# Moving the adjacency-to-mask conversion from the GpSimd queue to the Vector queue, with a new schedule for it

A Trainium2 kernel in raw Bass, reviewed for correctness before it was run.

## The reference

~~~python
import numpy as np
import jax
import jax.numpy as jnp
def _softmax(x, axis=-1):
    return jax.nn.softmax(x, axis=axis)
def _gelu(x):
    return jax.nn.gelu(x, approximate=True)
def _silu(x):
    return jax.nn.silu(x)
def _sigmoid(x):
    return jax.nn.sigmoid(x)
def _layernorm(x, axis=-1, eps=1e-05):
    m = jnp.mean(x, axis=axis, keepdims=True)
    v = jnp.var(x, axis=axis, keepdims=True)
    return (x - m) / jnp.sqrt(v + eps)
def _scatter_add(tgt, idx, src, axis=0):
    return tgt.at[idx].add(src)
def _segment_sum(src, seg, n):
    return jax.ops.segment_sum(src, seg, n)
kernel_name = 'mk_adj_preln_d1_adj_r2_42ec4a'
def setup_inputs(seed: int=0):
    np.random.seed(seed)
    _w = jnp.asarray
    def _rec_inputs():
        import jax
        import jax.numpy as jnp
        _gk = jax.random.key(seed)
        x = -0.001003 + 1 * jax.random.normal(jax.random.fold_in(_gk, 1), (6144, 128), jnp.float32)
        _a = jax.random.bernoulli(jax.random.fold_in(_gk, 2), 0.000651042, (6144, 6144))
        adj = _a.astype(jnp.int32)
        return (x, adj)
    x, adj = _rec_inputs()
    def _L0_gnn_setup():
        import jax, jax.numpy as jnp
        import numpy as np
        M = 6144
        N = 6144
        D = 128
        TEMPERATURE = 0.07
        NEG_PAD = jnp.float32(-2 ** 32 + 1)
        key = jax.random.key(seed)
        k1, k2, k3, k4 = jax.random.split(key, 4)
        xx_anchor = jax.random.normal(k1, (M, D), dtype=jnp.float32)
        inp = jax.random.normal(k2, (N, D), dtype=jnp.float32)
        adj = (jax.random.uniform(k3, (M, N)) < 0.002).astype(jnp.int32)
        limit = jnp.sqrt(6.0 / (D + D)).astype(jnp.float32)
        weight = jax.random.uniform(k4, (D, D), minval=-limit, maxval=limit, dtype=jnp.float32)
        return {'xx_anchor': xx_anchor, 'input': inp, 'adj': adj, 'weight': weight}
    _L0_gnn_all = _L0_gnn_setup()
    _L0_gnn_in = {k: v for k, v in _L0_gnn_all.items() if k in ('input', 'weight')}
    del _L0_gnn_all
    return {'x': x, 'adj': adj, 'L0_gnn_input': _L0_gnn_in['input'], 'L0_gnn_weight': _L0_gnn_in['weight']}
def reference(x, adj, L0_gnn_input, L0_gnn_weight):
    import jax
    import jax.numpy as jnp
    def _L0_gnn_ref(xx_anchor, input, adj, weight):
        import jax, jax.numpy as jnp
        import numpy as np
        M = 6144
        N = 6144
        D = 128
        TEMPERATURE = 0.07
        NEG_PAD = jnp.float32(-2 ** 32 + 1)
        anchor_adj = jnp.einsum('md,de,ne->mn', xx_anchor, weight, input)
        scores = jnp.where(adj > 0, anchor_adj, NEG_PAD)
        atten = jax.nn.softmax(scores / TEMPERATURE, axis=1)
        return atten @ input
    h = jnp.maximum(_layernorm(x, axis=-1), 0.0)
    x = x + _L0_gnn_ref(h, L0_gnn_input, adj, L0_gnn_weight)
    return x
_drawn_inputs = setup_inputs
def setup_inputs(seed=0):
    import zlib
    import numpy as np
    out = dict(_drawn_inputs(seed))
    spreads = {}
    factors = {}
    for name, (base, spread) in spreads.items():
        noise = np.random.default_rng([zlib.crc32(name.encode()), seed]).standard_normal(out[name].shape)
        drawn = base * np.exp(spread * noise) if base else spread * noise
        out[name] = jnp.asarray(drawn.astype(out[name].dtype))
    for name, factor in factors.items():
        out[name] = (out[name] * factor).astype(out[name].dtype)
    return out
~~~

## The kernel before

This version passed the check below.

~~~python
import concourse.bass as bass
from concourse import mybir
from contextlib import ExitStack
def gnn_masked_attention_kernel(
    nc: bass.Bass,
    x: bass.AP,
    adj: bass.AP,
    nodes: bass.AP,
    weight: bass.AP,
    out: bass.AP,
):
    fp32 = mybir.dt.float32
    fp32r = mybir.dt.float32r
    bf16 = mybir.dt.bfloat16
    fp16 = mybir.dt.float16
    int32 = mybir.dt.int32
    ALU = mybir.AluOpType
    ACT = mybir.ActivationFunctionType
    AX = mybir.AxisListType
    M, D = x.shape
    N = nodes.shape[0]
    P = 128
    TILES = M // P
    BLOCKS = N // P
    TURN = 512
    TURNS = N // TURN
    PER_TURN = TURN // P
    SCORE = 1024
    SCORES = N // SCORE
    CONV = 2048
    CONVS = N // CONV
    PER_CONV = CONV // SCORE
    PER_EXP = SCORE // TURN
    PARTS = 4
    PART = BLOCKS // PARTS
    PART_TURNS = TURNS // PARTS
    EXPONENT = 0xFF << 23
    NODES_TOP = 14
    LEAST_FIELD = 16
    EPS = 1e-5
    SMALL = 2.0 ** -64
    EXP_SCALE = 2.0 ** 64 / 0.07
    LOWEST = -3.0e38
    AHEAD = 2
    BANKS = 3
    S_AT = {0: 1, 2: 2, 3: 3, 5: 4, 6: 5}
    H_AT = 4
    E_EARLY = (0, 1)
    E_LATE = {1: 2, 3: 3, 5: 4, 7: 5}
    adj_v = adj.rearrange("(t p) n -> t p n", p=P)
    x_v = x.rearrange("(t p) d -> t p d", p=P)
    out_v = out.rearrange("(t p) d -> t p d", p=P)
    nodes_v = nodes.rearrange("(b p) d -> p b d", p=P)
    ctx = ExitStack()
    with ctx:
        def sb(name, shape, dt):
            return ctx.enter_context(nc.sbuf_tensor(name, shape, dt))
        def pb(name, shape, dt):
            return ctx.enter_context(nc.psum_tensor(name, shape, dt))
        def sem(name):
            return ctx.enter_context(nc.semaphore(name))
        yT_hi = sb("yT_hi", [P, N], fp32r)
        yT_lo = sb("yT_lo", [P, N], fp32r)
        v = sb("v", [P, BLOCKS, 2, D], fp16)
        nodes_raw = sb("nodes_raw", [P, BLOCKS, D], fp32)
        probs = sb("probs", [P, 2, N], fp32)
        adj_i = sb("adj_i", [P, CONVS, CONV], int32)
        absent = sb("absent", [P, CONVS, CONV], bf16)
        pT_hi = sb("pT_hi", [P, BANKS, TURN], fp16)
        pT_lo = sb("pT_lo", [P, BANKS, TURN], fp16)
        hT = sb("hT", [P, 2, P], fp32)
        hT_hi = sb("hT_hi", [P, 2, P], fp32r)
        hT_lo = sb("hT_lo", [P, 2, P], fp32r)
        h = sb("h", [P, 2, D], fp32)
        x_ln = sb("x_ln", [P, 2, D], fp32)
        x_res = sb("x_res", [P, 2, D], fp32)
        fin_a = sb("fin_a", [P, 2, D], fp32)
        fin = sb("fin", [P, 2, D], fp32)
        ident = sb("ident", [P, P], fp32)
        w = sb("w", [P, D], fp32)
        wT = sb("wT", [P, D], fp32)
        minus_half = sb("minus_half", [P, 1], fp32)
        stats = sb("stats", [P, 2, 6], fp32)
        mean_var = sb("mean_var", [P, 2, 2], fp32)
        var_eps = sb("var_eps", [P, 2, 1], fp32)
        rstd = sb("rstd", [P, 2, 1], fp32)
        chunk_max = sb("chunk_max", [P, 2, SCORES], fp32)
        row_max = sb("row_max", [P, 2, 1], fp32)
        neg_max = sb("neg_max", [P, 2, 1], fp32)
        chunk_sum = sb("chunk_sum", [P, 2, SCORES], fp32)
        row_sum = sb("row_sum", [P, 2, 1], fp32)
        recip = sb("recip", [P, 2, 1], fp32)
        inv_sum = sb("inv_sum", [P, 2, 1], fp32)
        part_max = sb("part_max", [P, PARTS], fp32)
        nodes_max = sb("nodes_max", [P, 1], fp32)
        nodes_top = sb("nodes_top", [P, 1], fp32)
        field = sb("field", [P, 1], int32)
        down = sb("down", [P, 1], int32)
        scale_bits = sb("scale_bits", [P, 1], int32)
        unscale_bits = sb("unscale_bits", [P, 1], int32)
        scale = scale_bits[:, :].bitcast(fp32)
        unscale = unscale_bits[:, :].bitcast(fp32)
        nodesT = probs[:, 1, 0:2 * TURN].rearrange("p (s n) -> p s n", s=2)
        ps_s = [pb(f"ps_s{i}", [P, SCORE], fp32) for i in range(2)]
        ps_t = [pb(f"ps_t{i}", [P, TURN], fp32) for i in range(BANKS)]
        ps_o = pb("ps_o", [P, 512], fp32)
        w_in = sem("w_in")
        nodes_in = [sem(f"nodes_in{i}") for i in range(PARTS)]
        x_ln_in = [sem(f"x_ln_in{i}") for i in range(2)]
        x_res_in = [sem(f"x_res_in{i}") for i in range(2)]
        adj_in = [sem(f"adj_in{i}") for i in range(CONVS)]
        stored = [sem(f"stored{i}") for i in range(2)]
        ident_zero = sem("ident_zero")
        ident_done = sem("ident_done")
        half_done = sem("half_done")
        absent_done = sem("absent_done")
        stats_done = sem("stats_done")
        aggr_done = sem("aggr_done")
        var_done = sem("var_done")
        rstd_done = sem("rstd_done")
        h_done = sem("h_done")
        h_turned = sem("h_turned")
        hT_hi_done = sem("hT_hi_done")
        hT_lo_done = sem("hT_lo_done")
        turned = sem("turned")
        w_turned = sem("w_turned")
        wT_done = sem("wT_done")
        nodes_turned = sem("nodes_turned")
        nodesT_done = sem("nodesT_done")
        part_max_done = sem("part_max_done")
        nodes_max_done = sem("nodes_max_done")
        nodes_top_done = sem("nodes_top_done")
        scale_steps = sem("scale_steps")
        turn_freed = sem("turn_freed")
        y_made = sem("y_made")
        y_hi_done = sem("y_hi_done")
        y_lo_done = sem("y_lo_done")
        v_hi_done = sem("v_hi_done")
        v_lo_done = sem("v_lo_done")
        scores_made = sem("scores_made")
        taken = sem("taken")
        max_done = sem("max_done")
        neg_max_done = sem("neg_max_done")
        exp_done = sem("exp_done")
        pT_hi_done = sem("pT_hi_done")
        pv_done = sem("pv_done")
        sum_done = sem("sum_done")
        recip_done = sem("recip_done")
        inv_done = sem("inv_done")
        fin_a_done = sem("fin_a_done")
        fin_done = sem("fin_done")
        pool_waited = sem("pool_waited")
        dve_waited = sem("dve_waited")
        def turn_no(t, k):
            return t * TURNS + k
        nodes_bank = ps_t[0:2]
        y_bank = [ps_t[2], ps_o]
        H_PLACE = 1 + sum(k < H_AT for k in S_AT)
        ROUND = SCORES + 1
        def score_no(u, j):
            return u * ROUND + (2 + SCORES - ROUND + j + (j >= H_PLACE))
        def h_no(u):
            return u * ROUND + (2 + SCORES - 2 * ROUND + H_PLACE)
        def score_area(u_par, j):
            return ps_s[(u_par * ROUND + 2 + SCORES - ROUND + j + (j >= H_PLACE)) % 2]
        def h_area(u_par):
            return ps_s[(u_par * ROUND + 2 + SCORES + H_PLACE) % 2]
        def steps(eng, step):
            for t in range(3):
                step(t, t % 2, t)
            with eng.Fori(3, TILES - 4, 2) as i:
                step(i, 1, None)
                step(i + 1, 0, None)
            for t in range(TILES - 3, TILES):
                step(t, t % 2, t)
        def loads(u, s):
            return u * 8 + (16 - 8 * s)
        def has(at, ahead):
            return at is None or at + ahead < TILES
        block = ctx.enter_context(nc.Block())
        @block.sync
        def _(sp):
            sp.dma_start(w[:, :], weight).then_inc(w_in, 16)
            for t in range(2):
                sp.dma_start(x_ln[:, t, :], x_v[t]).then_inc(x_ln_in[t], 16)
            for i in range(PARTS):
                blocks = slice(i * PART, (i + 1) * PART)
                sp.dma_start(nodes_raw[:, blocks, :], nodes_v[:, blocks, :]).then_inc(nodes_in[i], 16)
                if i != 1:
                    c = max(i - 1, 0)
                    sp.dma_start(adj_i[:, c, :], adj_v[0][:, c * CONV:(c + 1) * CONV]).then_inc(adj_in[c], 16)
            sp.dma_start(x_res[:, 0, :], x_v[0]).then_inc(x_res_in[0], 16)
            sp.wait_ge(h_done, 1)
            sp.dma_start(x_ln[:, 0, :], x_v[2]).then_inc(x_ln_in[0], 16)
            for c in range(CONVS):
                sp.wait_ge(absent_done, c + 1)
                sp.dma_start(adj_i[:, c, :], adj_v[1][:, c * CONV:(c + 1) * CONV]).then_inc(adj_in[c], 16)
            def step(t, par, at):
                if has(at, 3):
                    sp.wait_ge(h_done, t + 2)
                    s = (par + 3) % 2
                    sp.dma_start(x_ln[:, s, :], x_v[t + 3]).then_inc(x_ln_in[s], 16)
                if has(at, 2):
                    for c in range(CONVS):
                        sp.wait_ge(absent_done, t * CONVS + (CONVS + c + 1))
                        sp.dma_start(adj_i[:, c, :], adj_v[t + 2][:, c * CONV:(c + 1) * CONV])\
                            .then_inc(adj_in[c], 16)
                if has(at, 1):
                    if at != 0:
                        sp.wait_ge(fin_done, t)
                    s = (par + 1) % 2
                    sp.dma_start(x_res[:, s, :], x_v[t + 1]).then_inc(x_res_in[s], 16)
            steps(sp, step)
        @block.gpsimd
        def _(pool):
            nc.gpsimd.memset(ident[:, :], 0.0).then_inc(ident_zero, 1)
            nc.gpsimd.memset(minus_half[:, :], -0.5).then_inc(half_done, 1)
            pool.wait_ge(ident_zero, 1)
            nc.gpsimd.affine_select(out=ident[:, :], in_=ident[:, :], compare_op=ALU.not_equal, fill=1.0,
                                    base=0, pattern=[[-1, P]], channel_multiplier=1).then_inc(ident_done, 1)
            pool.wait_ge(half_done, 1)
            def make_h(u, s, free):
                pool.wait_ge(aggr_done, u + 1)
                pool.sem_inc(pool_waited, 1)
                nc.gpsimd.tensor_scalar(var_eps[:, s, :], mean_var[:, s, 1:2], EPS, None, ALU.add)\
                    .then_inc(var_done, 1)
                pool.wait_ge(var_done, u + 1)
                nc.gpsimd.tensor_tensor(rstd[:, s, :], var_eps[:, s, :], minus_half[:, :], ALU.pow)\
                    .then_inc(rstd_done, 1)
                pool.wait_ge(rstd_done, u + 1)
                if free:
                    pool.wait_ge(h_turned, u - 1)
                pool.sem_inc(pool_waited, 1)
                nc.gpsimd.tensor_scalar(h[:, s, :], x_ln[:, s, :], mean_var[:, s, 0:1], rstd[:, s, :],
                                        ALU.subtract, ALU.mult).then_inc(h_done, 1)
            def convert(u, c, free, at=None):
                pool.wait_ge(adj_in[c], u * 16 + 16)
                if free:
                    last = PER_CONV * (c + 1) - 1
                    pool.wait_ge(taken, 2 + last + 1 if at == 0 else score_no(u - 1, last) + 1)
                pool.sem_inc(pool_waited, 1)
                nc.gpsimd.tensor_scalar(absent[:, c, :], adj_i[:, c, :], 0.0, None, ALU.is_le)\
                    .then_inc(absent_done, 1)
            make_h(0, 0, False)
            make_h(1, 1, False)
            for c in range(CONVS):
                convert(0, c, False)
            pool.wait_ge(nodes_max_done, 1)
            nc.gpsimd.partition_all_reduce(nodes_top[:, :], nodes_max[:, :], P, bass.bass_isa.ReduceOp.max)\
                .then_inc(nodes_top_done, 1)
            def step(t, par, at):
                if has(at, 1):
                    for c in range(CONVS):
                        convert(t + 1, c, True, at)
                if has(at, 2):
                    make_h(t + 2, par, True)
            steps(pool, step)
        @block.scalar
        def _(act):
            def split_h(u, s, free):
                act.wait_ge(taken, h_no(u) + 1 if free else u + 1)
                if free:
                    act.wait_ge(scores_made, u * SCORES - SCORES)
                nc.scalar.activation(hT_hi[:, s, :], hT[:, s, :], ACT.Copy).then_inc(hT_hi_done, 1)
            def exp(u, s, c):
                act.wait_ge(neg_max_done, u + 1)
                part = probs[:, s, c * SCORE:(c + 1) * SCORE]
                nc.scalar.activation(part, part, ACT.Exp, bias=neg_max[:, s, :], scale=EXP_SCALE,
                                     accum_out=chunk_sum[:, s, c:c + 1]).then_inc(exp_done, 1)
            def v_hi(i):
                if i == 0:
                    act.wait_ge(scale_steps, 4)
                blocks = slice(i * PART, (i + 1) * PART)
                nc.scalar.activation(v[:, blocks, 0, :], nodes_raw[:, blocks, :], ACT.Copy, scale=scale)\
                    .then_inc(v_hi_done, 1)
            for k in range(TURNS + 1):
                if k < TURNS:
                    act.wait_ge(nodes_turned, k + 1)
                    if k >= 2:
                        act.wait_ge(y_made, k - 1)
                    nc.scalar.activation(nodesT[:, k % 2, :], nodes_bank[k % 2][:, :], ACT.Copy)\
                        .then_inc(nodesT_done, 1)
                if k >= 1:
                    act.wait_ge(y_made, k)
                    nc.scalar.activation(yT_hi[:, (k - 1) * TURN:k * TURN], y_bank[(k - 1) % 2][:, :], ACT.Copy)\
                        .then_inc(y_hi_done, 1)
                if k == 1:
                    for u in range(2):
                        split_h(u, u, False)
            for i in range(2):
                v_hi(i)
            for c in E_EARLY:
                exp(0, 0, c)
            def step(t, par, at):
                for k in range(TURNS):
                    act.wait_ge(turned, turn_no(t, k) + 1)
                    if k >= BANKS or at != 0:
                        act.wait_ge(pv_done, t * TURNS + (k + 1 - BANKS))
                    nc.scalar.activation(pT_hi[:, k % BANKS, :], ps_t[k % BANKS][:, :], ACT.Copy)\
                        .then_inc(pT_hi_done, 1)
                    if k in E_LATE:
                        exp(t, par, E_LATE[k])
                    if at == 0 and k in (2, 6):
                        v_hi(2 + k // 6)
                    if k == H_AT + 1 and has(at, 2):
                        split_h(t + 2, par, True)
                    if k == H_AT + 2 and at != 0:
                        act.wait_ge(fin_done, t)
                        act.dma_start(out_v[t - 1], fin[:, 1 - par, :]).then_inc(stored[1 - par], 16)
                if has(at, 1):
                    for c in E_EARLY:
                        exp(t + 1, 1 - par, c)
            steps(act, step)
            act.wait_ge(fin_done, TILES)
            last = (TILES - 1) % 2
            act.dma_start(out_v[TILES - 1], fin[:, last, :]).then_inc(stored[last], 16)
            for s in range(2):
                act.wait_ge(stored[s], 16 * (TILES // 2))
        @block.vector
        def _(dve):
            def x_stats(u, s):
                dve.wait_ge(x_ln_in[s], loads(u, s))
                nc.vector.bn_stats(stats[:, s, :], x_ln[:, s, :]).then_inc(stats_done, 1)
                dve.wait_ge(stats_done, u + 1)
                dve.sem_inc(dve_waited, 1)
                nc.vector.bn_aggr(mean_var[:, s, :], stats[:, s, :]).then_inc(aggr_done, 1)
            def relu_h(u, s, area):
                dve.wait_ge(h_turned, u + 1)
                nc.vector.tensor_scalar(hT[:, s, :], area[:, 0:P], 0.0, SMALL, ALU.max, ALU.mult)\
                    .then_inc(taken, 1)
            def lo_h(u, s):
                dve.wait_ge(hT_hi_done, u + 1)
                nc.vector.tensor_tensor(hT_lo[:, s, :], hT[:, s, :], hT_hi[:, s, :].bitcast(fp32), ALU.subtract)\
                    .then_inc(hT_lo_done, 1)
            def mask(u, s, j, area):
                dve.wait_ge(absent_done, u * CONVS + (j // PER_CONV + 1))
                dve.wait_ge(scores_made, u * SCORES + (j + 1))
                dve.sem_inc(dve_waited, 1)
                c, part = j // PER_CONV, j % PER_CONV
                nc.vector.tensor_tensor_reduce(
                    out=probs[:, s, j * SCORE:(j + 1) * SCORE],
                    in0=area[:, :], in1=absent[:, c, part * SCORE:(part + 1) * SCORE],
                    scale=1.0, scalar=LOWEST, op0=ALU.subtract, op1=ALU.max,
                    accum_out=chunk_max[:, s, j:j + 1]).then_inc(taken, 1)
            def find_max(u, s, chunks):
                dve.wait_ge(taken, chunks)
                nc.vector.tensor_reduce(row_max[:, s, :], chunk_max[:, s, :], AX.X, ALU.max).then_inc(max_done, 1)
            def negate_max(u, s):
                dve.wait_ge(max_done, u + 1)
                nc.vector.tensor_scalar(neg_max[:, s, :], row_max[:, s, :], -EXP_SCALE, None, ALU.mult)\
                    .then_inc(neg_max_done, 1)
            def invert_sum(u, s):
                dve.wait_ge(exp_done, u * SCORES + SCORES)
                nc.vector.reduce_sum(row_sum[:, s, :], chunk_sum[:, s, :], AX.X).then_inc(sum_done, 1)
                dve.wait_ge(sum_done, u + 1)
                nc.vector.reciprocal(recip[:, s, :], row_sum[:, s, :]).then_inc(recip_done, 1)
                dve.wait_ge(recip_done, u + 1)
                nc.vector.tensor_scalar(inv_sum[:, s, :], recip[:, s, :], unscale, None, ALU.mult)\
                    .then_inc(inv_done, 1)
            def finish(u, s, free):
                dve.wait_ge(inv_done, u + 1)
                dve.wait_ge(x_res_in[s], loads(u, s))
                dve.wait_ge(pv_done, u * TURNS + TURNS)
                nc.vector.scalar_tensor_tensor(out=fin_a[:, s, :], in0=ps_o[:, 0:D], scalar=inv_sum[:, s, :],
                                               in1=x_res[:, s, :], op0=ALU.mult, op1=ALU.add)\
                    .then_inc(fin_a_done, 1)
                dve.wait_ge(fin_a_done, u + 1)
                if free:
                    dve.wait_ge(stored[s], loads(u - 2, s))
                nc.vector.scalar_tensor_tensor(out=fin[:, s, :], in0=ps_o[:, D:2 * D], scalar=inv_sum[:, s, :],
                                               in1=fin_a[:, s, :], op0=ALU.mult, op1=ALU.add)\
                    .then_inc(fin_done, 1)
            def y_lo(k):
                dve.wait_ge(y_hi_done, k + 1)
                cols = slice(k * TURN, (k + 1) * TURN)
                nc.vector.tensor_tensor(yT_lo[:, cols], y_bank[k % 2][:, :], yT_hi[:, cols].bitcast(fp32),
                                        ALU.subtract).then_inc(y_lo_done, 1)
            def v_lo(i):
                dve.wait_ge(v_hi_done, i + 1)
                dve.wait_ge(scale_steps, 4)
                blocks = slice(i * PART, (i + 1) * PART)
                nc.vector.scalar_tensor_tensor(out=v[:, blocks, 1, :], in0=nodes_raw[:, blocks, :], scalar=scale,
                                               in1=v[:, blocks, 0, :], op0=ALU.mult, op1=ALU.subtract)\
                    .then_inc(v_lo_done, 1)
            def nodes_scale():
                dve.wait_ge(nodes_top_done, 1)
                nc.vector.tensor_scalar(field[:, :], nodes_top[:, :].bitcast(int32), EXPONENT, None,
                                        ALU.bitwise_and).then_inc(scale_steps, 1)
                dve.wait_ge(scale_steps, 1)
                nc.vector.tensor_scalar(down[:, :], field[:, :], float(LEAST_FIELD << 23),
                                        float((2 * 127 + NODES_TOP) << 23), ALU.max, ALU.subtract)\
                    .then_inc(scale_steps, 1)
                nc.vector.tensor_scalar(unscale_bits[:, :], field[:, :], float(LEAST_FIELD << 23),
                                        float(NODES_TOP << 23), ALU.max, ALU.subtract).then_inc(scale_steps, 1)
                dve.wait_ge(scale_steps, 3)
                nc.vector.tensor_scalar(scale_bits[:, :], down[:, :], -1.0, None, ALU.mult)\
                    .then_inc(scale_steps, 1)
            dve.wait_ge(w_turned, 1)
            nc.vector.tensor_copy(wT[:, :], ps_o[:, 0:D]).then_inc(wT_done, 1)
            x_stats(0, 0)
            x_stats(1, 1)
            def find_part_max(i):
                dve.wait_ge(nodes_in[i], 16)
                nc.vector.tensor_reduce(part_max[:, i:i + 1], nodes_raw[:, i * PART:(i + 1) * PART, :], AX.XY,
                                        ALU.max, apply_absolute_value=True).then_inc(part_max_done, 1)
            find_part_max(0)
            for u in range(2):
                relu_h(u, u, ps_s[u])
            for k in range(TURNS):
                y_lo(k)
                if k == 1:
                    for u in range(2):
                        lo_h(u, u)
                if k in (2, 3, 5):
                    find_part_max({2: 1, 3: 2, 5: 3}[k])
                if k == 6:
                    dve.wait_ge(part_max_done, PARTS)
                    nc.vector.reduce_max(nodes_max[:, :], part_max[:, :], AX.X).then_inc(nodes_max_done, 1)
                if k == 8:
                    nodes_scale()
                if k >= 4 and k % 2 == 0:
                    mask(0, 0, k // 2 - 2, ps_s[k // 2 % 2])
            mask(0, 0, SCORES - 2, ps_s[(SCORES - 2) % 2])
            mask(0, 0, SCORES - 1, ps_s[(SCORES - 1) % 2])
            find_max(0, 0, 2 + SCORES)
            negate_max(0, 0)
            v_lo(0)
            def step(t, par, at):
                nxt = 1 - par
                if at != 0:
                    finish(t - 1, nxt, at is None or at > 2)
                if at == 0:
                    mask(1, 1, 0, score_area(1, 0))
                for k in range(TURNS):
                    dve.wait_ge(pT_hi_done, t * TURNS + (k + 1))
                    nc.vector.tensor_tensor(pT_lo[:, k % BANKS, :], ps_t[k % BANKS][:, :],
                                            pT_hi[:, k % BANKS, :], ALU.subtract)\
                        .then_inc(turn_freed, 1)
                    if k >= 2 and S_AT.get(k - 2) == SCORES - 1 and has(at, 1):
                        find_max(t + 1, nxt, score_no(t + 1, SCORES - 1) + 1)
                    if k >= 3 and S_AT.get(k - 3) == SCORES - 1 and has(at, 1):
                        negate_max(t + 1, nxt)
                    if k - 1 in S_AT and has(at, 1):
                        j = S_AT[k - 1]
                        mask(t + 1, nxt, j, score_area(nxt, j))
                    if at == 0 and k in (2, 5, 8):
                        v_lo(1 + k // 3)
                    if k == 1 and has(at, 2):
                        x_stats(t + 2, par)
                    if k == H_AT + 1:
                        if has(at, 2):
                            relu_h(t + 2, par, h_area(par))
                        elif has(at, 1):
                            nc.vector.memset(hT[:, par, 0:1], 0.0).then_inc(taken, 1)
                    if k == H_AT + 5 and has(at, 2):
                        lo_h(t + 2, par)
                    if k == TURNS - 1:
                        invert_sum(t, par)
                if has(at, 2):
                    mask(t + 2, par, 0, score_area(par, 0))
            steps(dve, step)
            finish(TILES - 1, (TILES - 1) % 2, True)
        @block.tensor
        def _(pe):
            def turn_h(u, s, area):
                pe.wait_ge(h_done, u + 1)
                nc.tensor.transpose(area[:, 0:P], h[:, s, :], ident[:, :]).then_inc(h_turned, 1)
            def scores(s, j, area):
                for part, ys in ((hT_hi, (yT_hi, yT_lo)), (hT_lo, (yT_hi,))):
                    for q in range(SCORE // 512):
                        cols = slice(j * SCORE + q * 512, j * SCORE + (q + 1) * 512)
                        for n, y in enumerate(ys):
                            last = nc.tensor.matmul(area[:, q * 512:(q + 1) * 512], part[:, s, :], y[:, cols],
                                                    start=(part is hT_hi and n == 0), stop=(part is hT_lo))
                last.then_inc(scores_made, 1)
            def turn(t, s, k):
                for b in range(PER_TURN):
                    col = k * TURN + b * P
                    last = nc.tensor.transpose(ps_t[k % BANKS][:, b * P:(b + 1) * P], probs[:, s, col:col + P],
                                               ident[:, :])
                last.then_inc(turned, 1)
            def product(k):
                for b in range(PER_TURN):
                    blk = k * PER_TURN + b
                    end = blk == BLOCKS - 1
                    nc.tensor.matmul(ps_o[:, 0:2 * D], pT_hi[:, k % BANKS, b * P:(b + 1) * P],
                                     v[:, blk, :, :].rearrange("p s d -> p (s d)"),
                                     start=(blk == 0), stop=end, skip_group_check=True)
                    last = nc.tensor.matmul(ps_o[:, 0:D], pT_lo[:, k % BANKS, b * P:(b + 1) * P], v[:, blk, 0, :],
                                            start=False, stop=end, skip_group_check=True)
                last.then_inc(pv_done, 1)
            pe.wait_ge(ident_done, 1)
            pe.wait_ge(w_in, 16)
            nc.tensor.transpose(ps_o[:, 0:D], w[:, :], ident[:, :]).then_inc(w_turned, 1)
            for k in range(TURNS + 2):
                if k < TURNS:
                    if k % PART_TURNS == 0:
                        pe.wait_ge(nodes_in[k // PART_TURNS], 16)
                    if k >= 2:
                        pe.wait_ge(nodesT_done, k - 1)
                    for b in range(PER_TURN):
                        last = nc.tensor.transpose(nodes_bank[k % 2][:, b * P:(b + 1) * P],
                                                   nodes_raw[:, k * PER_TURN + b, :], ident[:, :])
                    last.then_inc(nodes_turned, 1)
                y = k - 1
                if 0 <= y < TURNS:
                    pe.wait_ge(nodesT_done, y + 1)
                    if y == 0:
                        pe.wait_ge(wT_done, 1)
                    if y >= 2:
                        pe.wait_ge(y_lo_done, y - 1)
                    nc.tensor.matmul(y_bank[y % 2][:, :], wT[:, :], nodesT[:, y % 2, :], start=True, stop=True)\
                        .then_inc(y_made, 1)
                if k == 1:
                    for u in range(2):
                        turn_h(u, u, ps_s[u])
                if k >= 3 and k % 2 == 1:
                    j = (k - 3) // 2
                    if j == 0:
                        pe.wait_ge(hT_lo_done, 1)
                    pe.wait_ge(y_lo_done, 2 * (j + 1))
                    pe.wait_ge(taken, j + 1)
                    scores(0, j, ps_s[j % 2])
            def step(t, par, at):
                nxt = 1 - par
                def next_scores(j):
                    pe.wait_ge(taken, score_no(t + 1, j) - 1)
                    scores(nxt, j, score_area(nxt, j))
                def first_scores(u, s):
                    pe.wait_ge(taken, score_no(u, 0) - 1)
                    pe.wait_ge(hT_lo_done, u + 1)
                    scores(s, 0, score_area(s, 0))
                def next_turn(k):
                    if k % PER_EXP == 0:
                        pe.wait_ge(exp_done, t * SCORES + (k // PER_EXP + 1))
                    if at != 0 or k >= BANKS:
                        pe.wait_ge(turn_freed, turn_no(t, k) + 1 - BANKS)
                    turn(t, par, k)
                if at == 0:
                    first_scores(1, 1)
                    next_scores(1)
                for k in range(AHEAD):
                    next_turn(k)
                for k in range(TURNS):
                    if k + AHEAD < TURNS:
                        next_turn(k + AHEAD)
                    if k in S_AT and has(at, 1) and not (at == 0 and S_AT[k] == 1):
                        next_scores(S_AT[k])
                    if k == H_AT and has(at, 2):
                        pe.wait_ge(taken, h_no(t + 2) - 1)
                        turn_h(t + 2, par, h_area(par))
                    if k == 0 and at != 0:
                        pe.wait_ge(fin_done, t)
                    if k == TURNS - 1 and has(at, 2):
                        first_scores(t + 2, par)
                    pe.wait_ge(turn_freed, turn_no(t, k) + 1)
                    if at == 0 and k % PART_TURNS == 0:
                        pe.wait_ge(v_lo_done, k // PART_TURNS + 1)
                    product(k)
            steps(pe, step)
_INS = ["x", "adj", "L0_gnn_input", "L0_gnn_weight"]
def kernel(**inputs):
    import numpy as _np
    import concourse.bacc as _bacc
    from concourse import mybir as _mybir
    from concourse.bass_utils import run_bass_kernel_spmd as _run
    nc = _bacc.Bacc("TRN2", target_bir_lowering=False, num_devices=1)
    arrays, args = {}, []
    for name in _INS:
        a = _np.ascontiguousarray(inputs[name])
        arrays[f"in_{name}_dram"] = a
        args.append(nc.dram_tensor(f"in_{name}_dram", a.shape, _mybir.dt.from_np(a.dtype), kind="ExternalInput").ap())
    shape = inputs["x"].shape
    args.append(nc.dram_tensor("out_0_dram", shape, _mybir.dt.float32, kind="ExternalOutput").ap())
    gnn_masked_attention_kernel(nc, *args)
    r = _run(nc, [arrays], core_ids=[0])
    return r.results[0]["out_0_dram"]
~~~

## The change

The int32 adjacency chunks are turned into the bf16 `absent` mask on the Vector engine instead of GpSimd, so GpSimd keeps the layer norm and one all-reduce. Tile 0 and tile 1 are converted during the prologue, between the `y_lo` and `mask` work. In the main loop each step converts the three chunks of tile t+2 at k = 2, 5 and 8, just after the masks that last read those chunks. This places the conversion ahead of its use and keeps the loads running ahead.

~~~diff
--- before.py
+++ after.py
@@ -232,27 +232,14 @@
                     pool.wait_ge(h_turned, u - 1)
                 pool.sem_inc(pool_waited, 1)
                 nc.gpsimd.tensor_scalar(h[:, s, :], x_ln[:, s, :], mean_var[:, s, 0:1], rstd[:, s, :],
                                         ALU.subtract, ALU.mult).then_inc(h_done, 1)
-            def convert(u, c, free, at=None):
-                pool.wait_ge(adj_in[c], u * 16 + 16)
-                if free:
-                    last = PER_CONV * (c + 1) - 1
-                    pool.wait_ge(taken, 2 + last + 1 if at == 0 else score_no(u - 1, last) + 1)
-                pool.sem_inc(pool_waited, 1)
-                nc.gpsimd.tensor_scalar(absent[:, c, :], adj_i[:, c, :], 0.0, None, ALU.is_le)\
-                    .then_inc(absent_done, 1)
             make_h(0, 0, False)
             make_h(1, 1, False)
-            for c in range(CONVS):
-                convert(0, c, False)
             pool.wait_ge(nodes_max_done, 1)
             nc.gpsimd.partition_all_reduce(nodes_top[:, :], nodes_max[:, :], P, bass.bass_isa.ReduceOp.max)\
                 .then_inc(nodes_top_done, 1)
             def step(t, par, at):
-                if has(at, 1):
-                    for c in range(CONVS):
-                        convert(t + 1, c, True, at)
                 if has(at, 2):
                     make_h(t + 2, par, True)
             steps(pool, step)
         @block.scalar
@@ -341,8 +328,16 @@
                     out=probs[:, s, j * SCORE:(j + 1) * SCORE],
                     in0=area[:, :], in1=absent[:, c, part * SCORE:(part + 1) * SCORE],
                     scale=1.0, scalar=LOWEST, op0=ALU.subtract, op1=ALU.max,
                     accum_out=chunk_max[:, s, j:j + 1]).then_inc(taken, 1)
+            def convert(u, c):
+                dve.wait_ge(adj_in[c], u * 16 + 16)
+                if not isinstance(u, int) or u > 0:
+                    last = PER_CONV * (c + 1) - 1
+                    first = isinstance(u, int) and u == 1
+                    dve.wait_ge(taken, 2 + last + 1 if first else score_no(u - 1, last) + 1)
+                nc.vector.tensor_scalar(absent[:, c, :], adj_i[:, c, :], 0.0, None, ALU.is_le)\
+                    .then_inc(absent_done, 1)
             def find_max(u, s, chunks):
                 dve.wait_ge(taken, chunks)
                 nc.vector.tensor_reduce(row_max[:, s, :], chunk_max[:, s, :], AX.X, ALU.max).then_inc(max_done, 1)
             def negate_max(u, s):
@@ -417,13 +412,19 @@
                     dve.wait_ge(part_max_done, PARTS)
                     nc.vector.reduce_max(nodes_max[:, :], part_max[:, :], AX.X).then_inc(nodes_max_done, 1)
                 if k == 8:
                     nodes_scale()
+                if k in (3, 6, 9):
+                    convert(0, k // 3 - 1)
+                if k == TURNS - 1:
+                    convert(1, 0)
                 if k >= 4 and k % 2 == 0:
                     mask(0, 0, k // 2 - 2, ps_s[k // 2 % 2])
             mask(0, 0, SCORES - 2, ps_s[(SCORES - 2) % 2])
             mask(0, 0, SCORES - 1, ps_s[(SCORES - 1) % 2])
             find_max(0, 0, 2 + SCORES)
+            for c in range(1, CONVS):
+                convert(1, c)
             negate_max(0, 0)
             v_lo(0)
             def step(t, par, at):
                 nxt = 1 - par
@@ -442,8 +443,10 @@
                         negate_max(t + 1, nxt)
                     if k - 1 in S_AT and has(at, 1):
                         j = S_AT[k - 1]
                         mask(t + 1, nxt, j, score_area(nxt, j))
+                    if k in (2, 5, 8) and has(at, 2):
+                        convert(t + 2, k // 3)
                     if at == 0 and k in (2, 5, 8):
                         v_lo(1 + k // 3)
                     if k == 1 and has(at, 2):
                         x_stats(t + 2, par)
~~~

## The check

The check is the build for the chip, then a run in the instruction-level simulator with its race detector on. The run must end, and the outputs must be finite and agree with the reference within bounds. The ways it can end:

A. it passes
B. a data race: two accesses to the same memory (SBUF, PSUM or DRAM) that nothing orders, a PSUM bank conflict among them
C. a semaphore race: a wait that different increments can meet, or an increment or clear that is not ordered with a wait and can change what the wait sees
D. deadlock or hang: instructions wait on each other for ever, whether the build finds the cycle, the simulator stops, or the run times out
E. NaN or inf turns up in an output or on the way
F. wrong values: finite, but they differ from the reference by more than the check allows
G. a read of memory that was never written or still holds another tile's data, or an access out of bounds
H. the build refuses the kernel: no space, an operand or instruction that the hardware rules do not allow, or a check of the builder such as low-precision accumulation
I. the chip stops the program with an error

## The review, before the run

**Self-waits on `taken`.** This place deserves the least trust. `convert` now waits on a semaphore that its own queue increments, so a mask placed later in program order would hang it.
- Counts: `relu_h(0)` and `relu_h(1)` give 2, and the tile 0 masks give 3 to 8. For tile u ≥ 1, `score_no(u, j) = 7u + 1 + j + (j >= 4)`.
- Prologue: `convert(1, 0)` at k = 11 needs 4. Masks j = 0 to 3 ran at k = 4, 6, 8, 10, so the count is 6.
- `convert(1, 1)` needs 6 and `convert(1, 2)` needs 8. Both follow `find_max(0, 0, 2 + SCORES)`, which already waited for 8.
- Loop: masks of t+1 run as j = 1 at k = 1, j = 2 at k = 3, j = 3 at k = 4, j = 4 at k = 6, j = 5 at k = 7. Mask j = 0 ran before the k loop.
- `convert(t+2, 0)` at k = 2 needs j = 1, `convert(t+2, 1)` at k = 5 needs j = 3, and `convert(t+2, 2)` at k = 8 needs j = 5. Each is already issued.
- For t = 0 the thresholds are 10, 12 and 15. The count reaches 15 at k = 7 because `relu_h(2)` at k = 5 supplies number 12. The order within an iteration, mask then convert, agrees.

**`absent`: read after write.** `mask` waits `absent_done >= u * CONVS + (j // PER_CONV + 1)`. Increments come in order from one queue.
- Tile 0 chunks are made at k = 3, 6, 9. Their first masks are at k = 4, at k = 8 and after the loop.
- `mask(1, 1, 0)` needs 4, and six were issued before step 0.
- `mask(t + 2, par, 0)` at the end of a step needs the chunk from k = 2.

**`absent`: write after read.** The `taken` waits above close it.

**`adj_i` and `adj_in`.** The first loads carry no wait. Each reload waits for the `absent_done` of the chunk's previous conversion, so at most one DMA per `adj_in[c]` is in flight and each threshold `u * 16 + 16` means one load.

**Cross-engine cycle.** DVE step t at k = 2 needs the sync engine's tile t+2 load, which is behind three waits.
- `h_done >= t + 2` needs `x_stats(t+1)`, issued in DVE step t-1 at k = 1. It also needs `h_turned >= t`, an early PE event.
- `fin_done >= t - 1`, from the previous sync step, comes from `finish(t-2)` at the start of DVE step t-1.
- `absent_done` for `convert(t+1, c)` comes from DVE step t-1, or from the prologue when t = 0.
- None depends on a later DVE instruction. In the prologue, `convert(1, 0)` needs only `h_done >= 1` and `absent_done >= 1`.

**Trip coverage.** Steps 0–2, `Fori` 3–44 and 45–47 with `has(at, 2)` convert tiles 2 to 47; 0 and 1 are in the prologue. The sync loads use the same condition. `isinstance(u, int)` short-circuits before a loop expression meets `u > 0`.

**Orderings lost on GpSimd.** `make_h` no longer sits behind `taken`.
- `h` reuse is guarded by `pool.wait_ge(h_turned, u - 1)`.
- `rstd` and `mean_var` reuse are ordered through `h_done`, the sync load, `x_ln_in`, `bn_stats` and `aggr_done`.
- The all-reduce waits on `nodes_max_done`; `nodes_scale` at k = 8 waits on its result, which nothing on GpSimd now delays.

**PSUM.** `convert` touches none, and the order of bank users is unchanged.

**Operands and numerics.** `tensor_scalar` with int32 input and float immediates already runs on DVE in `nodes_scale`. The output is exactly 0 or 1 in bf16. The Vector page of the Trainium skill gives fp32 internal compute with integers converted, so 0/1 adjacency is exact.

**Missing `sem_inc`.** The old version had `pool.sem_inc(pool_waited, 1)` before the instruction, and the new one has no counterpart. Nothing waits on that semaphore. `finish` and `v_lo` already put several waits before a DVE instruction without one, and `relu_h` puts one wait before a `tensor_scalar` inside the loop.

Chances: A 90%, B 2%, C 1%, D 3%, E 0.5%, F 1%, G 0.5%, H 1.5%, I 0.5%.

Forecast: A

## The result

The version passed the check.

## An earlier try

An earlier version of this change failed with a data race:

~~~text
RaceCondition: Single-core race (core 0)
WRITE(absent) without proper synchronization with prior op READ(absent) which is DVE instruction #26, but this WRITE is only synchronized with DVE instructions through #22.
Prior Instruction I-939 : DVE TENSOR_TENSOR_REDUCE_SUB_MAX out=[dt.float32@probs_set+1024:[[12288, 128], [1, 1024]], dt.float32@chunk_max_set+1:[[12, 128], [1, 1]]] in=[dt.float32@ps_s1_set:[[1024, 128], [1, 1024]], dt.bfloat16@absent_set+1024:[[6144, 128], [1, 1024]], -300000000000000000000000000000000000000, 1] isa_opcode=174 verify=True op_name=TENSOR_TENSOR_REDUCE_SUB_MAX rd1_en=True subdim=0 shape=CustomDveShape.TTSS imm2=0.0 row=1 perf_max=0 stateful=False 
Current Instruction I-943 : DVE TensorScalarPtr wait:S[adj_in0]>=32 out=[dt.bfloat16@absent_set:[[6144, 128], [1, 2048]]] in=[dt.int32@adj_i_set:[[6144, 128], [1, 2048]], 0] op0=AluOpType.is_le reverse0=False op1=AluOpType.bypass reverse1=False apply_transpose=False is_tensor_scalar_addr=False is_scalar_tensor_tensor=False is_tensor_tensor_scan=False negate_second_output=False  update:S[absent_done]++1
~~~

From that version to this one:

~~~diff
--- before.py
+++ after.py
@@ -331,6 +331,10 @@
                     accum_out=chunk_max[:, s, j:j + 1]).then_inc(taken, 1)
             def convert(u, c):
                 dve.wait_ge(adj_in[c], u * 16 + 16)
+                if not isinstance(u, int) or u > 0:
+                    last = PER_CONV * (c + 1) - 1
+                    first = isinstance(u, int) and u == 1
+                    dve.wait_ge(taken, 2 + last + 1 if first else score_no(u - 1, last) + 1)
                 nc.vector.tensor_scalar(absent[:, c, :], adj_i[:, c, :], 0.0, None, ALU.is_le)\
                     .then_inc(absent_done, 1)
             def find_max(u, s, chunks):
@@ -411,14 +415,15 @@
                     nodes_scale()
                 if k in (3, 6, 9):
                     convert(0, k // 3 - 1)
+                if k == TURNS - 1:
+                    convert(1, 0)
                 if k >= 4 and k % 2 == 0:
                     mask(0, 0, k // 2 - 2, ps_s[k // 2 % 2])
-                if k in (7, 11):
-                    convert(1, k // 4 - 1)
             mask(0, 0, SCORES - 2, ps_s[(SCORES - 2) % 2])
             mask(0, 0, SCORES - 1, ps_s[(SCORES - 1) % 2])
             find_max(0, 0, 2 + SCORES)
-            convert(1, 2)
+            for c in range(1, CONVS):
+                convert(1, c)
             negate_max(0, 0)
             v_lo(0)
             def step(t, par, at):
~~~

## Which parts matter

Each of these was run through the same check:

- the change without its part at lines 236 to 247 (from `def convert(u, c, free, at=None):`) of the kernel before: failed with a data race ("RaceCondition: Single-core race (core 0) / READ(adj_i) without proper synchronization with prior op WRITE(adj_i) that updates adj_in0 to 32, but this READ only waited on adj_in0 >= 16. The prior op is SDMA packets on HWDGE queue of SP (qSPDynamicHW) engines 0,1,2,3,4,5,6,7,8,9,10,11,12,13,14,15 (#12 on engine 0). / Prior Instruction I-66 :  SP DMACopy wait:S[absent_done]>=1 out=[dt.int32@adj_i_set:[[6144, 128], [1, 2048]]] in=[dt.int32@in_adj_dram_set+786432:[[6144, 128], [1, 2048]]] queue=qSPDynamicHW mode=Copy oob_is_err=True cce_op=AluOpType.bypass si")

## Why

The riskiest reuse is `absent`. From tile 1 on, each `convert` overwrites a chunk that two masks of the previous tile read, and now all of these instructions sit on the Vector queue.

The earlier try shows that queue order alone does not satisfy the check. There `convert` waited only on `adj_in`, and the detector reported "WRITE(absent) without proper synchronization with prior op READ(absent)". The operands name the pair. The write waits for `adj_in0` at 32, so it is `convert(1, 0)`. The read uses `absent` at offset 1024 and writes `chunk_max` at +1, so it is tile 0's mask j = 1. That mask stood at k = 6 and the convert at k = 7, in the right program order, and the pair was still a race.

The version that passes waits for the mask's own completion:

`dve.wait_ge(taken, 2 + last + 1 if first else score_no(u - 1, last) + 1)`

For `convert(1, 0)`, `last` is 1 and the threshold is 4: two increments from `relu_h` and two from masks j = 0 and 1. The special case for u = 1 matters, because `score_no(0, 1) + 1` is 3, which names only mask j = 0. That slip was not run, and other waits might still have covered it.

In step 0 the thresholds are 10, 12 and 15. The count is 8 after the prologue and 9 after `mask(1, 1, 0)`. It is 10 after k = 1, 12 after k = 4 and 13 after `relu_h` at k = 5. Masks at k = 6 and k = 7 bring it to 15. The converts stand at k = 2, 5 and 8, after the increments they need, so the queue never waits on an instruction behind the wait. Had the convert of chunk 0 stood before the mask at k = 1, it would have hung (not run).

The second place is `adj_i`. The sync queue reloads a chunk once `absent_done` reaches `c + 1` for tile 1, or `t * CONVS + (CONVS + c + 1)` for tile t+2. These thresholds rely on each conversion adding one increment and on one converter per chunk.

The run that left out the removal at lines 236 to 247 tests this. GpSimd then still converts tile 0's chunks beside the Vector engine. Two engines read each chunk and both raise `absent_done`, so the count reaches 1 when only one of them has read. The detector saw the tile 1 load, issued on `absent_done` >= 1, unordered with a read that had waited only for `adj_in0` >= 16. The printed text does not name the reader's engine.

Reads of `absent` by `mask` stay behind `absent_done >= u * CONVS + (j // PER_CONV + 1)`. The Trainium skill page "VectorE: DVE Perf Modes" names a semaphore as one remedy for stale data on a same-engine read after write.

There is no cycle through the loads. The load of tile t+2 waits for `convert(t+1, c)`, which stands in Vector step t-1 or the prologue, ahead of the converts of step t that consume it.

Some points are not settled. The earlier try and the final version differ both in the `taken` wait and in where tile 1's converts stand. At k = 7 and k = 11 the counts would also have allowed the wait at the old places. At k = 11, mask j = 1 may be covered through the tensor queue's own wait on `taken` and `y_lo`'s wait on `y_hi_done`. No run separates the two edits, and none removes the wait in the main loop alone.

## On a chip

The pass does not show that the move is faster. The Trainium skill page "SBUF — State Buffer" says a Vector `tensor_scalar` in a 2-port mode that starts first locks GpSimd out for the whole instruction, so a conversion may delay `make_h`. This int32 to bf16 form appears to meet the conditions given there and for the engine (one source, both sides in SBUF, an even outermost dimension), but no run shows it entering such a mode.

## The review in hindsight

The forecast was right. The deciding step was counting `taken` against each convert: "Each is already issued", with 10, 12 and 15 matched to the masks at k = 1, 4 and 7. That closes the self-wait hang, and the same waits close the write after read.

The weight was uneven. The waits were examined mostly as a hang risk, and the overwrite of `absent` got one line: "The `taken` waits above close it." The line is correct. It does not say that program order on the Vector queue would not have been enough, which is what the earlier try failed on. It also leaves out why u = 1 needs its own threshold of 4 where `score_no` would give 3.

One number is loosely put. In "`relu_h(2)` at k = 5 supplies number 12", 12 is `h_no(2)`, counted from zero, while the thresholds beside it count increments from one. That instruction raises the count to 13. The conclusion does not change.

"Increments come in order from one queue" is the condition that was lost in the run that kept GpSimd's conversions of tile 0.

## What to carry to other kernels

When work moves onto the queue that already reads its output buffer, keep the semaphore wait that guarded the overwrite; the earlier try raced with reader and writer in correct order on one queue. Where that queue alone raises the semaphore, then check that the wait's threshold is reached by instructions that stand before it on that queue. When a producer moves between engines, remove it fully from the old one, because thresholds written for one increment per use no longer show that every reader has finished once two engines raise the count.
